# Decoder layer: causal self-attention, latent cross-attention and low-rank feed-forward, batches in pairs

A Trainium2 kernel in raw Bass, and a series of changes to it. Each change is traced through the code, then its result is given.

The kernel handles 16 batches as 8 pairs in nine pipelined bodies: body 0, a hardware loop for bodies 1 to 6, then bodies 7 and 8; each body has 12 groups. The tensor engine makes the cross-attention scores in units of 125 keys, the scalar engine writes their exponentials into `p_ring` (8 slots), and `sums` multiplies them with the latents into `pv_ps`. The softmax denominators are summed into `acc` by GpSimd for batches 0 to 14 and by the vector engine for batch 15, and step `DN` adds them over the keys. The row maxima go through the three `mx_ps` banks, and the other steps share the two `mi_ps` banks. Every engine except GpSimd takes its steps from `steps_of`, and semaphore counts order the engines among themselves.

## The inputs

The reference program's inputs, by name, type and shape:

~~~text
x: float32 [16, 56, 512]
ctx_4096: float32 [16, 1500, 512]
L0_attn_wq: float32 [512, 512]
L0_attn_wk: float32 [512, 128]
L0_attn_wv: float32 [512, 128]
L0_attn_wo: float32 [512, 512]
L0_xattn_Wq_d: float32 [512, 64]
L0_xattn_W_qk: float32 [64, 512]
L0_xattn_Wkv_d: float32 [512, 32]
L0_xattn_Wv_u: float32 [32, 512]
L0_ffn_gate: float32 [8, 16]
L0_ffn_kernel: float32 [512, 512]
L0_ffn_bias: float32 [512]
L0_ffn_lora_A: float32 [16, 32, 512]
L0_ffn_lora_B: float32 [16, 512, 32]
L0_ffn_lora_A_shared: float32 [32, 512]
L0_ffn_lora_B_shared: float32 [512, 32]
~~~

## The kernel

This version passes the check below. Parts that the changes do not touch are left out, as marked.

~~~python
from contextlib import ExitStack
import concourse.bass as bass
from concourse import mybir
F32 = mybir.dt.float32
F32R = mybir.dt.float32r
ALU = mybir.AluOpType
ACT = mybir.ActivationFunctionType
AX = mybir.AxisListType
B, S, D = 16, 56, 512
PAIRS = B // 2
SLOT = 64
CH = D // 128
G, R, HD = 8, 4, 16
H, L = 16, 32
LQ = D // 8
NK = 1500
KT = NK // 4
KC = 125
KG = KT // KC
HN = H * S
HALF = HN // 2
ROWT = HN // 128
KP = NK // 3
PIECES = ROWT * 3
RANK, NL = 32, 16
EPS = 1e-5
NEG = -1e30
PR = 8
STB = 2
MXB = 3
GROUPS = 2 * KG
ADDS = 4 * KG - 1
LOOP_BODIES = 2
FIRST_LOOPED, LAST_LOOPED = 1, 6
IDENT_MADE, MASKS_MADE, PADS_MADE, ALL_MADE = 2, 6, 10, 12
PIECES_IN = [3, 2, 4, 3, 0, 0, 0, 3, 4, 1, 3, 0]
STEPS = [
    [("Ah", "a"), ("M", 2), ("L0", "n"), ("M", 1), ("A", "a"), ("AS", "a"), ("N0", "n")],
    [("CT", "a"), ("M", 1), ("T1", "n")],
    [("K", "n"), ("M", 1), ("Qh", "n"), ("M", 3), ("Q1", "n")],
    [("M", 1), ("S0", "n"), ("S1", "n"), ("S2", "n"), ("S3", "n"), ("SM0", "n"), ("NM", "m"), ("SM1", "n")],
    [("SE0", "n"), ("Ah", "b"), ("MT", "m"), ("A", "b"), ("SE1", "n"), ("V", "n"), ("SN0", "n")],
    [("CT", "b"), ("AS", "b"), ("SN1", "n")],
    [("P0", "n"), ("M", 1), ("P1", "n"), ("M", 1), ("P2", "n"), ("P3", "n"), ("XC", "f"), ("M", 1)],
    [("O1", "n"), ("M", 3), ("Y", "f")],
    [("DN", "f"), ("Wh", "n"), ("M", 1), ("W1", "n"), ("M", 1), ("DT", "f"), ("N1", "n")],
    [("YT", "f"), ("T2", "n"), ("M", 2), ("CQ", "n"), ("H", "n"), ("N2", "f")],
    [("NM", "o"), ("T3", "f")],
    [("MT", "o"), ("F1", "f"), ("Fh", "f"), ("F2", "f")],
]
BANK = {"Ah": (1, 0), "A": (1, 0), "CT": (1, 0), "MT": (0, 1), "T1": 1, "K": 1, "Qh": 0, "Q1": 0,
        "S0": 1, "S1": 0, "S2": 1, "S3": 0, "V": 0, "P0": 1, "P1": 0, "P2": 1, "P3": 0, "O1": 0, "Y": 1,
        "DN": 1, "Wh": 0, "W1": 0, "DT": 1, "YT": 1, "T2": 0, "CQ": 0, "H": 1, "T3": 0,
        "F1": 0, "Fh": 1, "F2": 1}
def steps_of(i, g):
    done = sum(PIECES_IN[g // GROUPS * GROUPS:g + 1])
    done += sum(w for h in range(g // GROUPS * GROUPS, g) for name, w in STEPS[h] if name == "M")
    for name, w in STEPS[g]:
        if name == "M":
            if 2 * i + g // GROUPS < B:
                yield name, range(done, done + w)
            done += w
            continue
        n = {"n": i + 1, "f": i - 1, "a": 2 * i + 1, "b": 2 * i + 2, "m": 2 * i, "o": 2 * i + 1}[w]
        if 0 <= n < (PAIRS if w in "nf" else B):
            yield name, n
def pieces_within(g):
    done = sum(PIECES_IN[g // GROUPS * GROUPS:g])
    done += sum(w for h in range(g // GROUPS * GROUPS, g) for name, w in STEPS[h] if name == "M")
    return range(done, done + PIECES_IN[g])
def decoder_layer(nc, x, ctx_t, wq, wk, wv, wo, wq_d, w_qk, wkv_d, wv_u, gate_t, kern, bias,
                  lora_a, lora_b, lora_as, lora_bs, out):
    with ExitStack() as stack:
        rates = {}
        def sb(name, shape, dt=F32):
            return stack.enter_context(nc.sbuf_tensor(name, shape, dt))
        def bank(name):
            return stack.enter_context(nc.psum_tensor(name, [128, 512], F32))
        def sem(name, per_pair):
            s = stack.enter_context(nc.semaphore(name))
            rates[s.name] = per_pair * LOOP_BODIES
            return s
        ctx_sb = sb("ctx_sb", [128, 2, CH, NK])
        wq_sb = sb("wq_sb", [128, CH, D])
# ... lines 85 to 144 left out
        a_eff = nc.dram_tensor("a_eff", [PAIRS, D, RANK], F32).ap()
        b_eff = nc.dram_tensor("b_eff", [PAIRS, RANK, D], F32).ap()
# ... lines 147 to 170 left out
        ln = [sem("ln0", 3), sem("ln1", 4), sem("ln2", 5)]
        ln_eps = [sem(f"ln_eps{n}", 1) for n in range(3)]
        x3_base = sem("x3_base", 1)
        ln_pow = [sem(f"ln_pow{n}", 1) for n in range(3)]
        st_done = sem("st_done", 48)
        exp_done = sem("exp_done", 48)
        pv_done = sem("pv_done", 12)
        ox_sb = sem("ox_sb", 4)
        acc_done = sem("acc_done", 4 * ADDS)
        mx_done = sem("mx_done", 2 * PIECES)
        red_done = sem("red_done", 2 * PIECES)
        nm_step = sem("nm_step", 2 * 3)
        ps = {}
        for name in BANK:
            if name[-1] == "h":
                continue
            ps[name] = sem("ps_" + name, 2 if name in ("A", "CT", "MT") else 1)
        t1_sb = sem("t1_sb", 1)
        k_sb = sem("k_sb", 2)
# ... lines 190 to 204 left out
        ct_sb = sem("ct_sb", 2)
        mt_sb = sem("mt_sb", 2)
        yu_sb = sem("yu_sb", 1)
        dn_sb = sem("dn_sb", 1)
        r_sb = sem("r_sb", 1)
        t3_sb = sem("t3_sb", 1)
        f1_sb = sem("f1_sb", 1)
        f2_sb = sem("f2_sb", 1)
        def step_bank(name, n):
            b = BANK[name]
            return mi_ps[b[n % 2] if isinstance(b, tuple) else b]
        def lora_bank(q):
            return [*st_ps, *mx_ps, pv_ps][q % 6]
        block = stack.enter_context(nc.Block())
        def counter(at):
            def due(s, count):
                assert count > 0
                return count if at[0] is None else at[0] * rates[s.name] + count
            return due
        def run_bodies(eng, at, body):
            body(0)
            with eng.Fori(0, (LAST_LOOPED - FIRST_LOOPED + 1) // LOOP_BODIES) as rnd:
                at[0] = rnd
                for i in range(FIRST_LOOPED, FIRST_LOOPED + LOOP_BODIES):
                    body(i)
                at[0] = None
            for i in range(LAST_LOOPED + 1, PAIRS + 1):
                body(i)
        @block.sync
        def _(sp):
# ... lines 235 to 237 left out
            def pair_index(n):
                return n if at[0] is None else at[0] * LOOP_BODIES + n
            def batch_index(b):
                return b if at[0] is None else at[0] * (2 * LOOP_BODIES) + b
            def load_x(n):
                if n >= 2:
                    sp.wait_ge(ln[1], due(ln[1], 4 * (n - 2) + 1))
                for h in range(2):
                    dma(x_sb[h * SLOT:h * SLOT + S, n % 2, :], x[pair_index(n), h]).then_inc(x_in[n % 2], 16)
            def load_ctx(b):
                if b >= 2:
                    sp.wait_ge(ps["A"], due(ps["A"], b - 1))
                dma(ctx_sb[:, b % 2, :, :],
                    ctx_t[batch_index(b)].rearrange("(p c) k -> p c k", c=CH)).then_inc(ctx_in[b % 2], 16)
            def load_ab(n):
                dma(a_sb[:, :, 0:RANK],
                    a_eff[pair_index(n)].rearrange("(c p) r -> p c r", p=128)).then_inc(ab_in, 16)
                dma(b_sb[0:RANK, :], b_eff[pair_index(n)]).then_inc(ab_in, 16)
            def spread_ct(b):
                for part, dst in ((0, 0), (1, L), (0, 2 * L)):
                    if dst == 0:
                        sp.wait_ge(a_hi, due(a_hi, b + 1))
                    if dst == L:
                        sp.wait_ge(a_lo, due(a_lo, b + 1))
                    for t in range(4):
                        dma(c_st[dst:dst + L, b % 4, t * KT:(t + 1) * KT].bitcast(F32),
                            ct_hl[t * L:(t + 1) * L, part, :].bitcast(F32)).then_inc(cst_in[b % 4], 16)
            def spread_q(n):
                for part, dst in ((0, 0), (0, L), (1, 2 * L)):
                    if dst == 0:
                        sp.wait_ge(qh_hi, due(qh_hi, n + 1))
                    if part == 1:
                        sp.wait_ge(qh_lo, due(qh_lo, n + 1))
                    for t in range(4):
                        dma(q_st[dst:dst + L, n % 2, :, t * 4 * S:(t + 1) * 4 * S].bitcast(F32),
                            q_hl[t * L:(t + 1) * L, part, :, :].bitcast(F32)).then_inc(q_in[n % 2], 16)
            def spread_m(b):
                sp.wait_ge(mt_sb, due(mt_sb, b + 1))
                for part in range(2):
                    dma(q_st[96 + part:97 + part, b // 2 % 2, b % 2, :].bitcast(F32)
                        .rearrange("a (j p) -> a j p", p=128),
                        m_t[part * ROWT:(part + 1) * ROWT, :]).then_inc(m_in[b % 2], 16)
            def store_y(n):
                sp.wait_ge(f2_sb, due(f2_sb, n + 1))
                for h in range(2):
                    dma(out[pair_index(n), h], x3n[h * SLOT:h * SLOT + S, :]).then_inc(y_out, 16)
            sp.wait_ge(dve_c, due(dve_c, 1))
            load_x(0)
# ... lines 286 to 297 left out
            for half in range(2):
                dma(wqk_sb[half * LQ:(half + 1) * LQ, :], w_qk).then_inc(w_cross, 16)
            for t in range(4):
                dma(wvu_sb[t * L:(t + 1) * L, :], wv_u).then_inc(w_cross, 16)
# ... lines 302 to 304 left out
            dma(kern_sb[:, :, :], kern.rearrange("(c p) n -> p c n", p=128)).then_inc(w_ffn, 16)
            sp.wait_ge(pool_c, due(pool_c, PADS_MADE))
            dma(a_sb[:, :, RANK:2 * RANK], lora_as.rearrange("(c p) r -> p c r", p=128)).then_inc(w_ffn, 16)
            dma(b_sb[RANK:2 * RANK, :], lora_bs).then_inc(w_ffn, 16)
# ... lines 309 to 311 left out
            def body(i):
                if 2 * i + 2 < B:
                    load_x(i + 1)
                    load_ctx(2 * i + 2)
                for g in range(2 * GROUPS):
                    for name, n in steps_of(i, g):
                        if name == "A":
                            spread_ct(n)
                            if n % 2 and n + 2 < B:
                                load_ctx(n + 2)
                        elif name == "MT":
                            spread_m(n)
                        elif name == "Y":
                            load_ab(n)
                        elif name == "H":
                            spread_q(n)
                        elif name == "F2":
                            store_y(n)
            run_bodies(sp, at, body)
            sp.wait_ge(y_out, due(y_out, 32 * PAIRS + 16))
        @block.tensor
        def _(pe):
# ... lines 334 to 336 left out
            def four_transposes(bank_, src):
                for c in range(4):
                    last = pe.transpose(bank_[:, c * 128:(c + 1) * 128], src[:, c * 128:(c + 1) * 128], ident[:, :])
                return last
            def queries(o, heads):
                for r in heads:
                    for c in range(CH):
                        last = mm(o[:, r * 128:(r + 1) * 128], wq_sb[:, c, r * 128:(r + 1) * 128],
                                  xnt[:, c, :], start=(c == 0), stop=(c == CH - 1))
                return last
            def latents(o, slot, chunks):
                for c in chunks:
                    for t in range(4):
                        last = mm(o[t * L:(t + 1) * L, 0:KT], wkv_sb[:, c, :],
                                  ctx_sb[:, slot, c, t * KT:(t + 1) * KT], start=(c == 0), stop=(c == CH - 1))
                return last
            def step(name, n, i=0, g=0):
# ... lines 354 to 434 left out
                elif name == "Ah":
                    if n % 2 == 0 and n:
                        pe.wait_ge(s1_sb, due(s1_sb, 2 * n + 3))
                    pe.wait_ge(ctx_in[slot], due(ctx_in[slot], 16 * (n // 2 + 1)))
                    latents(o, slot, (0, 1))
                    return
# ... lines 441 to 446 left out
                elif name == "MT":
                    if n % 2 == 0 and n + 2 < B:
                        pe.wait_ge(s1_sb, due(s1_sb, 2 * n + 8))
                    if n == B - 2:
                        pe.wait_ge(ct_sb, due(ct_sb, B))
                    if n % 2 and n + 1 < B:
                        pe.wait_ge(qh_lo, due(qh_lo, n // 2 + 2))
                    pe.wait_ge(nm_step, due(nm_step, 3 * n + 3))
                    last = pe.transpose(o[0:2 * ROWT, 0:128],
                                        nm_hl[:, :, :].rearrange("p a j -> p (a j)").bitcast(F32), ident[:, :])
                elif name == "Y":
                    if n + 2 >= PAIRS:
                        pe.wait_ge(f2_sb, due(f2_sb, n))
                    pe.wait_ge(ox_sb, due(ox_sb, 4 * n + 4))
                    for h in range(H):
                        t, q = h % 4, h // 4
                        last = mm(o[t * 32:(t + 1) * 32, q * 2 * S:(q + 1) * 2 * S], wvu_sb[:, h * L:(h + 1) * L],
                                  ox[:, h, :, :].rearrange("p b s -> p (b s)"), start=True, stop=True)
                elif name == "DN":
                    pe.wait_ge(yu_sb, due(yu_sb, n + 1))
                    pe.wait_ge(acc_done, due(acc_done, 4 * ADDS * (n + 1)))
                    for t in range(4):
                        last = mm(o[t * L:(t + 1) * L, :], ones[0:KC, :], acc[:, slot, t:H:4, :], start=True, stop=True)
                elif name == "DT":
                    pe.wait_ge(dn_sb, due(dn_sb, n + 1))
                    last = four_transposes(o, den)
                elif name == "YT":
                    pe.wait_ge(r_sb, due(r_sb, n + 1))
                    pe.wait_ge(yu_sb, due(yu_sb, n + 1))
                    last = four_transposes(o, y_t[:, :, :].rearrange("p q s -> p (q s)"))
                elif name == "T3":
                    if n + 2 == PAIRS:
                        pe.wait_ge(mt_sb, due(mt_sb, B - 1))
                    pe.wait_ge(ln[2], due(ln[2], 5 * n + 5))
                    last = four_transposes(o, x3n)
                elif name == "F1":
                    pe.wait_ge(t3_sb, due(t3_sb, n + 1))
                    pe.wait_ge(ab_in, due(ab_in, 32 * (n + 1)))
# ... lines 485 to 493 left out
                elif name == "F2":
# ... lines 495 to 497 left out
                    last = mm(o[:, :], ax_t[:, :], b_sb[:, :], start=False, stop=True)
                last.then_inc(ps[name], 1)
            def scores(b, g, t):
                unit = b * 24 + g * 4 + t
                half, k = g // KG, g % KG
                if g == 0 and t == 0:
                    pe.wait_ge(m_in[b % 2], due(m_in[b % 2], 32 * (b // 2 + 1)))
                if unit >= STB:
                    pe.wait_ge(exp_done, due(exp_done, unit - STB + 1))
                mm(st_ps[unit % STB][0:KC, 0:HALF], c_st[:, b % 4, t * KT + k * KC:t * KT + (k + 1) * KC],
                   q_st[:, b // 2 % 2, b % 2, half * HALF:(half + 1) * HALF],
                   start=True, stop=True).then_inc(st_done, 1)
            def sums(b, g):
                half, k = g // KG, g % KG
                pe.wait_ge(exp_done, due(exp_done, b * 24 + g * 4 + 4))
                if g == 0:
                    pe.wait_ge(ct_sb, due(ct_sb, b + 1))
                if k == 0 and b * 2 + half:
                    pe.wait_ge(ox_sb, due(ox_sb, b * 2 + half))
                for t in range(4):
                    unit = b * 24 + g * 4 + t
                    last = mm(pv_ps[t * L:(t + 1) * L, 0:HALF], c_nat[:, b % 4, k, t * L:(t + 1) * L],
                              p_ring[:, unit % PR, :], start=(k == 0), stop=(k == KG - 1))
                last.then_inc(pv_done, 1)
            def maxima(b, p):
                j, k = p // 3, p % 3
                if p == 0:
                    pe.wait_ge(cst_in[b % 4], due(cst_in[b % 4], 16 * 12 * (b // 4 + 1)))
                    pe.wait_ge(q_in[b // 2 % 2], due(q_in[b // 2 % 2], 16 * 12 * (b // 4 + 1)))
                if b * PIECES + p >= MXB:
                    pe.wait_ge(red_done, due(red_done, b * PIECES + p - MXB + 1))
                mm(mx_ps[(b * PIECES + p) % MXB][:, 0:KP], q_st[0:96, b // 2 % 2, b % 2, j * 128:(j + 1) * 128],
                   c_st[0:96, b % 4, k * KP:(k + 1) * KP], start=True, stop=True).then_inc(mx_done, 1)
            def lora_factors(since, until):
                pe.wait_ge(raw_in, due(raw_in, 16 * 3))
                pe.wait_ge(dve_c, due(dve_c, 4))
                for q in range(since, until):
                    if q >= 6:
                        pe.wait_ge(lora_sb, due(lora_sb, q - 5))
                    mm(lora_bank(q)[0:64, :], gkron[:, :, :].rearrange("p i e -> p (i e)"),
                       lora_raw[q // 4][:, q % 4 * 512:(q % 4 + 1) * 512], start=True, stop=True)\
                        .then_inc(lora_ps, 1)
            pe.wait_ge(pool_c, due(pool_c, IDENT_MADE))
            step("T1", 0)
            pe.wait_ge(w_attn, due(w_attn, 16 * 4))
# ... lines 543 to 556 left out
            pe.wait_ge(w_cross, due(w_cross, 16 * 7))
            pe.wait_ge(pool_c, due(pool_c, PADS_MADE))
            for name in ("CQ", "H"):
                step(name, 0)
            pe.wait_ge(w_ffn, due(w_ffn, 16 * 3))
            pe.wait_ge(y_out, due(y_out, 16))
            pe.wait_ge(lora_sb, due(lora_sb, 8))
            pe.wait_ge(pool_c, due(pool_c, ALL_MADE))
            def body(i):
                for g in range(2 * GROUPS):
                    part, gg = g // GROUPS, g % GROUPS
                    bs, bm = 2 * i - 1 + part, 2 * i + part
                    todo = pieces_within(g) if bm < B else []
                    bl, gl = (bs, gg - 1) if gg else (bs - 1, GROUPS - 1)
                    for t in range(4):
                        if 0 <= bs < B:
                            scores(bs, gg, t)
                        for p in todo[t:t + 1]:
                            maxima(bm, p)
                        if t == 1 and 0 <= bl < B:
                            sums(bl, gl)
                    for name, n in steps_of(i, g):
                        step(name, n, i, g)
            run_bodies(pe, at, body)
        @block.scalar
        def _(act):
            at = [None]
            due = counter(at)
            def copy(dst, src, scale=1.0):
                return act.activation(dst, src, ACT.Copy, scale=scale)
            def step(name, n, i=0, g=0):
                if name == "XC":
                    act.wait_ge(ln[1], due(ln[1], 4 * n + 4))
                    if n + 2 >= PAIRS:
                        act.wait_ge(f2_sb, due(f2_sb, n))
                    copy(x3[:, :], x2_sb[:, n % 2, :]).then_inc(x3_base, 1)
                    return
                if name not in ("T1", "V", "Q1", "P0", "P1", "P2", "P3", "SE0", "SE1", "O1", "T2", "CQ", "H", "A",
                                "CT", "MT", "Y", "DN", "T3", "F1"):
                    return
                if name in ("SE0", "SE1"):
                    k = int(name[2])
                    rows = p1[:, k * 2 * G:(k + 1) * 2 * G, 0:S]
                    act.wait_ge(soft, due(soft, 4 * n + 2 * k + 2))
                    act.activation(rows, rows, ACT.Exp).then_inc(soft_e, 1)
                    return
                o = step_bank(name, n)
                act.wait_ge(ps[name], due(ps[name], n + 1))
                if name == "T1":
                    copy(xnt[:, :, :].rearrange("p c s -> p (c s)"), o[:, :]).then_inc(t1_sb, 1)
                elif name == "V":
                    for b in range(2):
# ... lines 609 to 615 left out
                elif name[0] == "P":
                    copy(p1t[:, :, int(name[1]), :], o[:, :].rearrange("p (g s) -> p g s", g=4)).then_inc(pt_sb, 1)
                elif name == "O1":
                    copy(qt[:, :, :].rearrange("p r (b s) -> p b r s", b=2),
                         o[:, :].rearrange("p (b r s) -> p b r s", b=2, r=R)).then_inc(o1_sb, 1)
                elif name == "T2":
                    copy(xnt[:, :, :].rearrange("p c s -> p (c s)"), o[:, :]).then_inc(t2_sb, 1)
                elif name == "CQ":
                    copy(cqt[:, :], o[:, 0:128]).then_inc(cq_sb, 1)
                elif name == "H":
                    if n >= 2:
                        act.wait_ge(st_done, due(st_done, 24 * (2 * n - 2)))
                    if n:
                        act.wait_ge(q_in[(n - 1) % 2], due(q_in[(n - 1) % 2], 16 * 12 * ((n - 1) // 2 + 1)))
                    copy(q_hl[:, 0, :, :].rearrange("p b (j s) -> p b j s", s=S),
                         o[:, 0:448].rearrange("p (j b s) -> p b j s", j=4, b=2)).then_inc(qh_hi, 1)
                elif name == "A":
                    if n:
                        act.wait_ge(a_lo, due(a_lo, n))
                    copy(ct_f[:, :], o[:, 0:KT]).then_inc(a_f, 1)
                elif name == "CT":
                    copy(c_nat[:, n % 4, :, :].rearrange("p k l -> p (k l)"), o[0:KC, 0:KG * 128])\
                        .then_inc(ct_sb, 1)
                elif name == "MT":
                    if n:
                        act.wait_ge(m_in[(n - 1) % 2], due(m_in[(n - 1) % 2], 32 * ((n - 1) // 2 + 1)))
                    copy(m_t[:, :], o[0:2 * ROWT, 0:128]).then_inc(mt_sb, 1)
                elif name == "Y":
                    copy(y_t[:, :, :].rearrange("p q (b s) -> p q b s", b=2)[:, :, :, 0:S],
                         o[:, 0:448].rearrange("p (q b s) -> p q b s", q=4, b=2)).then_inc(yu_sb, 1)
                elif name == "DN":
                    copy(den[:, :], o[:, :]).then_inc(dn_sb, 1)
                elif name == "T3":
                    copy(xnt[:, :, :].rearrange("p c s -> p (c s)"), o[:, :]).then_inc(t3_sb, 1)
                elif name == "F1":
                    copy(ax_t[0:2 * RANK, :], o[0:2 * RANK, 0:128]).then_inc(f1_sb, 1)
            def exponentials(b, g):
                half = g // KG
                for t in range(4):
                    unit = b * 24 + g * 4 + t
                    act.wait_ge(st_done, due(st_done, unit + 1))
                    old = unit - PR
                    if old >= 0:
                        act.wait_ge(pv_done, due(pv_done, old // 4 + 1))
                        act.wait_ge(acc_done, due(acc_done, old // 12 * ADDS + max(old % 12, 1)))
                    act.activation(p_ring[:, unit % PR, :], st_ps[unit % STB][0:KC, 0:HALF], ACT.Exp,
                                   scale=float(L) ** -0.5).then_inc(exp_done, 1)
            def out_of_sums(b, half):
                act.wait_ge(pv_done, due(pv_done, b * 6 + half * KG + KG))
                if b % 2 == 0 and half == 0 and b:
                    act.wait_ge(ps["Y"], due(ps["Y"], b // 2))
                copy(ox[:, half * 8:half * 8 + 8, b % 2, :],
                     pv_ps[:, 0:HALF].rearrange("p (h s) -> p h s", h=8)).then_inc(ox_sb, 1)
            act.wait_ge(dve_c, due(dve_c, 2))
            def lora_out(since, until):
                for q in range(since, until):
                    act.wait_ge(lora_ps, due(lora_ps, q + 1))
                    copy(lora_eff[q // 4][:, q % 4 * 512:(q % 4 + 1) * 512], lora_bank(q)[0:64, :])\
                        .then_inc(lora_sb, 1)
            for name in ("T1", "Q1", "SE0", "SE1", "A", "V", "CT"):
# ... lines 676 to 679 left out
            lora_out(6, 8)
            act.wait_ge(lora_sb, due(lora_sb, 8))
            for k, dst in enumerate((a_eff, b_eff)):
                act.dma_start(dst.rearrange("i (e f) r -> (i e) (f r)", e=8), lora_eff[k][:, 0:2048])\
                    .then_inc(eff_out, 16)
            for name in ("T2", "CQ", "H"):
                step(name, 0)
            act.wait_ge(eff_out, due(eff_out, 32))
            def body(i):
                for g in range(2 * GROUPS):
                    part, gg = g // GROUPS, g % GROUPS
                    bs = 2 * i - 1 + part
                    if 0 <= bs < B:
                        exponentials(bs, gg)
                    bl, gl = (bs, gg - 1) if gg else (bs - 1, GROUPS - 1)
                    if 0 <= bl < B and gl % KG == KG - 1:
                        out_of_sums(bl, gl // KG)
                    for name, n in steps_of(i, g):
                        step(name, n, i, g)
            run_bodies(act, at, body)
        @block.vector
        def _(ve):
            at = [None]
            due = counter(at)
            def statistics(which, n, src):
                s = ln[which]
                k = (3 * n, 4 * n + 1, 5 * n + 2)[which]
                ve.bn_stats(stats[:, which, 0:6], src).then_inc(s, 1)
                ve.wait_ge(s, due(s, k + 1))
                ve.tensor_copy(stats[:, which, 6:7], eps_col[:, :])
                ve.bn_aggr(mv[:, which, :], stats[:, which, 0:6]).then_inc(s, 1)
            def normalise(which, n, src, dst):
                ve.wait_ge(ln_pow[which], due(ln_pow[which], n + 1))
                ve.tensor_scalar(dst, src, mv[:, which, 0:1], rstd[:, which, 1:2], ALU.subtract, ALU.mult)\
                    .then_inc(ln[which], 1)
            def step(name, n, i=0, g=0):
# ... lines 716 to 720 left out
                if name == "L0":
                    ve.wait_ge(x_in[slot], due(x_in[slot], 32 * (n // 2 + 1)))
                    statistics(0, n, x_sb[:, slot, :])
                elif name == "N0":
# ... lines 725 to 758 left out
                elif name == "W1":
                    if n >= 2:
                        ve.wait_ge(x3_base, due(x3_base, n - 1))
                    ve.tensor_tensor(x2_sb[:, slot, :], o[:, :], x_sb[:, slot, :], ALU.add).then_inc(ln[1], 1)
                    ve.wait_ge(ln[1], due(ln[1], 4 * n + 1))
                    statistics(1, n, x2_sb[:, slot, :])
# ... lines 765 to 772 left out
                elif name == "YT":
# ... lines 774 to 779 left out
                    ve.wait_ge(x3_base, due(x3_base, n + 1))
                    ve.tensor_tensor(x3[:, :], x3n[:, :], x3[:, :], ALU.add).then_inc(ln[2], 1)
                    ve.wait_ge(ln[2], due(ln[2], 5 * n + 2))
                    statistics(2, n, x3[:, :])
                elif name == "F2":
                    ve.tensor_tensor(x3n[:, :], o[:, :], x3[:, :], ALU.add).then_inc(f2_sb, 1)
            def softmax(n, k):
                rows = p1[:, k * 2 * G:(k + 1) * 2 * G, 0:S]
                most = sm[:, 0, k * 2 * G:(k + 1) * 2 * G]
                ve.wait_ge(s1_sb, due(s1_sb, 4 * n + 2 * k + 2))
                ve.tensor_reduce(most, rows, AX.X, ALU.max).then_inc(soft, 1)
                ve.wait_ge(soft, due(soft, 4 * n + 2 * k + 1))
                ve.tensor_tensor(rows, rows, most.unsqueeze(2).to_broadcast([128, 2 * G, S]), ALU.subtract)\
                    .then_inc(soft, 1)
            def softmax_end(n, k):
                rows = p1[:, k * 2 * G:(k + 1) * 2 * G, 0:S]
                total, inverse = (sm[:, j, k * 2 * G:(k + 1) * 2 * G] for j in (1, 2))
                ve.wait_ge(soft_e, due(soft_e, 2 * n + k + 1))
                ve.tensor_reduce(total, rows, AX.X, ALU.add).then_inc(soft_n, 1)
                ve.wait_ge(soft_n, due(soft_n, 6 * n + 3 * k + 1))
                ve.reciprocal(inverse, total).then_inc(soft_n, 1)
                ve.wait_ge(soft_n, due(soft_n, 6 * n + 3 * k + 2))
                ve.tensor_tensor(rows, rows, inverse.unsqueeze(2).to_broadcast([128, 2 * G, S]), ALU.mult)\
                    .then_inc(soft_n, 1)
            def add_up_last():
                b = B - 1
                ve.wait_ge(acc_done, due(acc_done, 2 * b * ADDS))
                for half in range(2):
                    dst = acc[:, b // 2 % 2, half * 8:(half + 1) * 8, b % 2 * SLOT:b % 2 * SLOT + S]
                    for k in range(1, ADDS + 1):
                        unit = (b * 2 + half) * 12 + k
                        ve.wait_ge(exp_done, due(exp_done, unit + 1))
                        if k == 1:
                            first = p_ring[:, (unit - 1) % PR, :].rearrange("p (h s) -> p h s", s=S)
                        else:
                            ve.wait_ge(acc_done, due(acc_done, (b * 2 + half) * ADDS + k - 1))
                            first = dst
                        ve.tensor_tensor(dst, first, p_ring[:, unit % PR, :].rearrange("p (h s) -> p h s", s=S),
                                         ALU.add).then_inc(acc_done, 1)
            def reduce_piece(b, p):
                unit = b * PIECES + p
                ve.wait_ge(mx_done, due(mx_done, unit + 1))
                ve.tensor_reduce(mx_p[:, p:p + 1], mx_ps[unit % MXB][:, 0:KP], AX.X, ALU.max).then_inc(red_done, 1)
            def negated_maxima(b):
                ve.wait_ge(red_done, due(red_done, (b + 1) * PIECES))
                ve.tensor_reduce(nm[:, :], mx_p[:, :].rearrange("p (j k) -> p j k", k=3), AX.X, ALU.max, negate=True)\
                    .then_inc(nm_step, 1)
                ve.wait_ge(nm_step, due(nm_step, 3 * b + 1))
                if b:
                    ve.wait_ge(ps["MT"], due(ps["MT"], b))
                ve.tensor_copy(nm_hl[:, 0, :], nm[:, :]).then_inc(nm_step, 1)
                ve.wait_ge(nm_step, due(nm_step, 3 * b + 2))
                ve.tensor_tensor(nm_hl[:, 1, :], nm[:, :], nm_hl[:, 0, :].bitcast(F32), ALU.subtract)\
                    .then_inc(nm_step, 1)
# ... lines 834 to 838 left out
            step("N0", 0)
            ve.wait_ge(pool_c, due(pool_c, IDENT_MADE))
            ve.tensor_reduce(gmask[:, :], ident[:, :].rearrange("p (g d) -> p g d", d=HD), AX.X, ALU.add)
            ve.tensor_reduce(e8[:, :], ident[:, :].rearrange("p (a e) -> p e a", e=8), AX.X, ALU.add)\
                .then_inc(dve_c, 1)
            ve.wait_ge(dve_c, due(dve_c, 3))
            step("K", 0)
            ve.wait_ge(pool_c, due(pool_c, MASKS_MADE))
            for name in ("S0", "S1", "S2", "S3"):
                step(name, 0)
            ve.wait_ge(raw_in, due(raw_in, 16 * 3))
            ve.tensor_tensor(gkron[:, :, :], g8[:, :].unsqueeze(2).to_broadcast([128, PAIRS, 8]),
                             e8[:, :].unsqueeze(1).to_broadcast([128, PAIRS, 8]), ALU.mult).then_inc(dve_c, 1)
            for name in ("SM0", "SM1", "SN0", "SN1", "AS"):
                step(name, 0)
            for name in ("W1", "N1", "H"):
                step(name, 0)
            def body(i):
                if i == PAIRS:
                    add_up_last()
                for g in range(2 * GROUPS):
                    part, gg = g // GROUPS, g % GROUPS
                    bm = 2 * i + part
                    if bm < B:
                        for p in pieces_within(g):
                            reduce_piece(bm, p)
                    for name, n in steps_of(i, g):
                        step(name, n, i, g)
            run_bodies(ve, at, body)
        @block.gpsimd
        def _(po):
            at = [None]
            due = counter(at)
            def add_up(b, half, since=1, until=ADDS):
                if 0 <= b < B:
                    base = (b * 2 + half) * ADDS
                    dst = acc[:, b // 2 % 2, half * 8:(half + 1) * 8, b % 2 * SLOT:b % 2 * SLOT + S]
                for k in range(since, until + 1):
                    if 0 <= b < B:
                        unit = (b * 2 + half) * 12 + k
                        po.wait_ge(exp_done, due(exp_done, unit + 1))
                        if k == 1:
                            first = p_ring[:, (unit - 1) % PR, :].rearrange("p (h s) -> p h s", s=S)
                        else:
                            po.wait_ge(acc_done, due(acc_done, base + k - 1))
                            first = dst
                        po.tensor_tensor(dst, first, p_ring[:, unit % PR, :].rearrange("p (h s) -> p h s", s=S),
                                         ALU.add).then_inc(acc_done, 1)
            def power(which, n):
                if not 0 <= n < PAIRS:
                    return
                po.wait_ge(ln[which], due(ln[which], (3 * n + 2, 4 * n + 3, 5 * n + 4)[which]))
                po.tensor_tensor(rstd[:, which, 0:1], mv[:, which, 1:2], eps_col[:, :], ALU.add)\
                    .then_inc(ln_eps[which], 1)
                po.wait_ge(ln_eps[which], due(ln_eps[which], n + 1))
                po.tensor_tensor(rstd[:, which, 1:2], rstd[:, which, 0:1], minus_half[:, :], ALU.pow)\
                    .then_inc(ln_pow[which], 1)
            made = [0]
            def make(instruction):
                made[0] += 1
                instruction.then_inc(pool_c, 1)
                po.wait_ge(pool_c, due(pool_c, made[0]))
            make(po.memset(ident[:, :], 0.0))
            make(po.affine_select(out=ident[:, :], in_=ident[:, :], compare_op=ALU.not_equal, fill=1.0,
                                  base=0, pattern=[[-1, 128]], channel_multiplier=1))
            assert made[0] == IDENT_MADE
            po.wait_ge(dve_c, due(dve_c, 2))
            power(0, 0)
            make(po.memset(cmask[:, :], 0.0))
            for h in range(2):
                half_mask = cmask[h * SLOT:(h + 1) * SLOT, :]
                make(po.affine_select(out=half_mask, in_=half_mask, compare_op=ALU.is_ge, fill=NEG, base=0,
                                      pattern=[[-1, S]], channel_multiplier=1))
            make(po.memset(p1[:, :, S:SLOT], 0.0))
            assert made[0] == MASKS_MADE
            make(po.memset(ones[:, :], 1.0))
            make(po.memset(y_t[:, :, :], 0.0))
            make(po.memset(ax_t[64:96, :], 1.0))
            make(po.memset(b_sb[64:96, :], 0.0))
            assert made[0] == PADS_MADE
            make(po.memset(c_st[96:98, :, :].bitcast(F32), 1.0))
            power(1, 0)
            po.wait_ge(eff_out, due(eff_out, 32))
            make(po.memset(acc[:, :, :, :], 1.0))
            assert made[0] == ALL_MADE
            def body(i):
                power(0, i + 1)
                if i < PAIRS:
                    for half in range(2):
                        add_up(2 * i - 1, half)
                add_up(2 * i, 0)
                power(1, i + 1)
                add_up(2 * i, 1, until=3)
                power(2, i - 1)
                add_up(2 * i, 1, since=4)
            run_bodies(po, at, body)
def kernel(**inputs):
# ... lines 936 to 960 left out
    for name, value in arrays.items():
        value = np.ascontiguousarray(value)
        feed[f"in_{name}"] = value
        ins[name] = nc.dram_tensor(f"in_{name}", value.shape, mybir.dt.from_np(value.dtype), kind="ExternalInput").ap()
    out = nc.dram_tensor("out_y", (PAIRS, 2, S, D), F32, kind="ExternalOutput").ap()
# ... lines 966 to 969 left out
~~~

## The check

Each version is built for the chip and then run in the instruction-level simulator with its race detector on. The run must end, and the outputs must be finite and agree with the reference within bounds. A version can fail by a data race (a PSUM bank conflict among them), a semaphore race, a deadlock, NaN or inf, wrong values, a read of memory that it has not written, or a refusal by the build. The simulator fills memory that was never written with NaN and refuses most reads of bytes that still belong to an earlier tile.

## Change 1, to the kernel above

~~~diff
--- before.py
+++ after.py
@@ -32,7 +32,7 @@
 ADDS = 4 * KG - 1
 LOOP_BODIES = 2
 FIRST_LOOPED, LAST_LOOPED = 1, 6
-IDENT_MADE, MASKS_MADE, PADS_MADE, ALL_MADE = 2, 6, 10, 12
+IDENT_MADE, MASKS_MADE, PADS_MADE, ALL_MADE = 2, 6, 11, 13
 PIECES_IN = [3, 2, 4, 3, 0, 0, 0, 3, 4, 1, 3, 0]
 STEPS = [
     [("Ah", "a"), ("M", 2), ("L0", "n"), ("M", 1), ("A", "a"), ("AS", "a"), ("N0", "n")],
@@ -64,6 +64,7 @@
         n = {"n": i + 1, "f": i - 1, "a": 2 * i + 1, "b": 2 * i + 2, "m": 2 * i, "o": 2 * i + 1}[w]
         if 0 <= n < (PAIRS if w in "nf" else B):
             yield name, n
+LAST_STEPS = {6: ["XC"], 7: ["DN", "Y"], 8: ["DT"], 9: ["YT", "N2"], 10: ["T3"], 11: ["F1", "Fh", "F2"]}
 def pieces_within(g):
     done = sum(PIECES_IN[g // GROUPS * GROUPS:g])
     done += sum(w for h in range(g // GROUPS * GROUPS, g) for name, w in STEPS[h] if name == "M")
@@ -211,6 +212,8 @@
         f1_sb = sem("f1_sb", 1)
         f2_sb = sem("f2_sb", 1)
         def step_bank(name, n):
+            if n == PAIRS - 1 and name in ("DN", "DT"):
+                return mx_ps[int(name == "DT")]
             b = BANK[name]
             return mi_ps[b[n % 2] if isinstance(b, tuple) else b]
         def lora_bank(q):
@@ -462,6 +465,11 @@
                         t, q = h % 4, h // 4
                         last = mm(o[t * 32:(t + 1) * 32, q * 2 * S:(q + 1) * 2 * S], wvu_sb[:, h * L:(h + 1) * L],
                                   ox[:, h, :, :].rearrange("p b s -> p (b s)"), start=True, stop=True)
+                elif name == "DN" and n == PAIRS - 1:
+                    pe.wait_ge(acc_done, due(acc_done, 2 * ADDS * (B - 1)))
+                    for t in range(4):
+                        last = mm(o[t * L:(t + 1) * L, :].rearrange("p (q b s) -> p q b s", q=4, b=2)[:, :, 0, 0:S],
+                                  ones[0:KC, :], acc[:, slot, t:H:4, 0:S], start=True, stop=True)
                 elif name == "DN":
                     pe.wait_ge(yu_sb, due(yu_sb, n + 1))
                     pe.wait_ge(acc_done, due(acc_done, 4 * ADDS * (n + 1)))
@@ -519,6 +527,17 @@
                     last = mm(pv_ps[t * L:(t + 1) * L, 0:HALF], c_nat[:, b % 4, k, t * L:(t + 1) * L],
                               p_ring[:, unit % PR, :], start=(k == 0), stop=(k == KG - 1))
                 last.then_inc(pv_done, 1)
+            def last_counts(g):
+                b, half, k = B - 1, g // KG, g % KG
+                pe.wait_ge(exp_done, due(exp_done, b * 24 + g * 4 + 4))
+                if g == 0:
+                    pe.wait_ge(red_done, due(red_done, B * PIECES))
+                for u in range(4):
+                    ring = p_ring[:, (b * 24 + g * 4 + u) % PR, :].rearrange("p (q t s) -> p t q s", q=2, t=4)
+                    for t in range(4):
+                        cells = mx_ps[0][t * L:(t + 1) * L, :].rearrange("p (q b s) -> p q b s", q=4, b=2)
+                        mm(cells[:, half * 2:half * 2 + 2, 1, 0:S], ones[0:KC, :], ring[:, t, :, :],
+                           start=(k == 0 and u == 0), stop=(k == KG - 1 and u == 3))
             def maxima(b, p):
                 j, k = p // 3, p % 3
                 if p == 0:
@@ -573,6 +592,8 @@
                             scores(bs, gg, t)
                         for p in todo[t:t + 1]:
                             maxima(bm, p)
+                        if t == 1 and bl == B - 1:
+                            last_counts(gl)
                         if t == 1 and 0 <= bl < B:
                             sums(bl, gl)
                     for name, n in steps_of(i, g):
@@ -644,7 +665,8 @@
                     copy(y_t[:, :, :].rearrange("p q (b s) -> p q b s", b=2)[:, :, :, 0:S],
                          o[:, 0:448].rearrange("p (q b s) -> p q b s", q=4, b=2)).then_inc(yu_sb, 1)
                 elif name == "DN":
-                    copy(den[:, :], o[:, :]).then_inc(dn_sb, 1)
+                    copy(den[:, :].rearrange("p (q b s) -> p q b s", q=4, b=2)[:, :, :, 0:S],
+                         o[:, :].rearrange("p (q b s) -> p q b s", q=4, b=2)[:, :, :, 0:S]).then_inc(dn_sb, 1)
                 elif name == "T3":
                     copy(xnt[:, :, :].rearrange("p c s -> p (c s)"), o[:, :]).then_inc(t3_sb, 1)
                 elif name == "F1":
@@ -657,7 +679,8 @@
                     old = unit - PR
                     if old >= 0:
                         act.wait_ge(pv_done, due(pv_done, old // 4 + 1))
-                        act.wait_ge(acc_done, due(acc_done, old // 12 * ADDS + max(old % 12, 1)))
+                        if old < (B - 1) * 24:
+                            act.wait_ge(acc_done, due(acc_done, old // 12 * ADDS + max(old % 12, 1)))
                     act.activation(p_ring[:, unit % PR, :], st_ps[unit % STB][0:KC, 0:HALF], ACT.Exp,
                                    scale=float(L) ** -0.5).then_inc(exp_done, 1)
             def out_of_sums(b, half):
@@ -801,21 +824,6 @@
                 ve.wait_ge(soft_n, due(soft_n, 6 * n + 3 * k + 2))
                 ve.tensor_tensor(rows, rows, inverse.unsqueeze(2).to_broadcast([128, 2 * G, S]), ALU.mult)\
                     .then_inc(soft_n, 1)
-            def add_up_last():
-                b = B - 1
-                ve.wait_ge(acc_done, due(acc_done, 2 * b * ADDS))
-                for half in range(2):
-                    dst = acc[:, b // 2 % 2, half * 8:(half + 1) * 8, b % 2 * SLOT:b % 2 * SLOT + S]
-                    for k in range(1, ADDS + 1):
-                        unit = (b * 2 + half) * 12 + k
-                        ve.wait_ge(exp_done, due(exp_done, unit + 1))
-                        if k == 1:
-                            first = p_ring[:, (unit - 1) % PR, :].rearrange("p (h s) -> p h s", s=S)
-                        else:
-                            ve.wait_ge(acc_done, due(acc_done, (b * 2 + half) * ADDS + k - 1))
-                            first = dst
-                        ve.tensor_tensor(dst, first, p_ring[:, unit % PR, :].rearrange("p (h s) -> p h s", s=S),
-                                         ALU.add).then_inc(acc_done, 1)
             def reduce_piece(b, p):
                 unit = b * PIECES + p
                 ve.wait_ge(mx_done, due(mx_done, unit + 1))
@@ -854,8 +862,6 @@
             for name in ("W1", "N1", "H"):
                 step(name, 0)
             def body(i):
-                if i == PAIRS:
-                    add_up_last()
                 for g in range(2 * GROUPS):
                     part, gg = g // GROUPS, g % GROUPS
                     bm = 2 * i + part
@@ -915,6 +921,7 @@
             make(po.memset(y_t[:, :, :], 0.0))
             make(po.memset(ax_t[64:96, :], 1.0))
             make(po.memset(b_sb[64:96, :], 0.0))
+            make(po.memset(den[:, :], 1.0))
             assert made[0] == PADS_MADE
             make(po.memset(c_st[96:98, :, :].bitcast(F32), 1.0))
             power(1, 0)
~~~

The last batch's softmax denominators move from `add_up_last` on the vector engine to `last_counts`, which accumulates them on the tensor engine in `mx_ps[0]`, where the last pair's `DN` adds the other batch. Two things are to be checked: whether the counts in `mx_ps[0]` survive every later `start` in that bank, and whether each `p_ring` slot is overwritten only after all its readers, without the `acc_done` wait.

`last_counts` writes `mx_ps[0]` at columns 64 to 119 of each 128-column block: half 0 fills blocks 0 and 1 in groups 0 to 2, half 1 blocks 2 and 3 in groups 3 to 5, each `t` in its own 32-partition quadrant. Its first call waits `red_done` for 336, all reductions, and `todo` is empty in body 8. The later starts are those of half 1 and of `DN` (g 8, columns 0 to 55 of each block). Each comes after the earlier group's last matmul. The Trainium skill's PSUM page states that a start clears only written-bits and leaves unwritten bytes as they are, so the counts stay.

Slots are reused eight units later. For `old` below 360 the `acc_done` wait remains; its largest value is 29 * 11 + 11 = 330, which GpSimd's 15 batches supply. Units 360 to 375 are read by `last_counts`, then `sums`. The skill's TensorE page says matmuls complete in program order, so `pv_done` from `sums` covers both readers.

Verdict: it passes the check.

Result: the version passed the check.

## Change 2, on top of change 1

~~~diff
--- before.py
+++ after.py
@@ -53,6 +53,10 @@
         "DN": 1, "Wh": 0, "W1": 0, "DT": 1, "YT": 1, "T2": 0, "CQ": 0, "H": 1, "T3": 0,
         "F1": 0, "Fh": 1, "F2": 1}
 def steps_of(i, g):
+    if i == PAIRS:
+        for name in LAST_STEPS.get(g, []):
+            yield name, PAIRS - 1
+        return
     done = sum(PIECES_IN[g // GROUPS * GROUPS:g + 1])
     done += sum(w for h in range(g // GROUPS * GROUPS, g) for name, w in STEPS[h] if name == "M")
     for name, w in STEPS[g]:
@@ -65,6 +69,12 @@
         if 0 <= n < (PAIRS if w in "nf" else B):
             yield name, n
 LAST_STEPS = {6: ["XC"], 7: ["DN", "Y"], 8: ["DT"], 9: ["YT", "N2"], 10: ["T3"], 11: ["F1", "Fh", "F2"]}
+DVE_HALVES = [(B - 3, 1), (B - 2, 1), (B - 1, 0)]
+PE_HALF = (B - 1, 1)
+def pool_adds(b, half):
+    return ADDS * (b * 2 + half - sum(h < (b, half) for h in DVE_HALVES + [PE_HALF]))
+def dve_adds(b, half):
+    return ADDS * sum(h < (b, half) for h in DVE_HALVES)
 def pieces_within(g):
     done = sum(PIECES_IN[g // GROUPS * GROUPS:g])
     done += sum(w for h in range(g // GROUPS * GROUPS, g) for name, w in STEPS[h] if name == "M")
@@ -178,6 +188,7 @@
         pv_done = sem("pv_done", 12)
         ox_sb = sem("ox_sb", 4)
         acc_done = sem("acc_done", 4 * ADDS)
+        acc_dve = sem("acc_dve", 0)
         mx_done = sem("mx_done", 2 * PIECES)
         red_done = sem("red_done", 2 * PIECES)
         nm_step = sem("nm_step", 2 * 3)
@@ -465,11 +476,6 @@
                         t, q = h % 4, h // 4
                         last = mm(o[t * 32:(t + 1) * 32, q * 2 * S:(q + 1) * 2 * S], wvu_sb[:, h * L:(h + 1) * L],
                                   ox[:, h, :, :].rearrange("p b s -> p (b s)"), start=True, stop=True)
-                elif name == "DN" and n == PAIRS - 1:
-                    pe.wait_ge(acc_done, due(acc_done, 2 * ADDS * (B - 1)))
-                    for t in range(4):
-                        last = mm(o[t * L:(t + 1) * L, :].rearrange("p (q b s) -> p q b s", q=4, b=2)[:, :, 0, 0:S],
-                                  ones[0:KC, :], acc[:, slot, t:H:4, 0:S], start=True, stop=True)
                 elif name == "DN":
                     pe.wait_ge(yu_sb, due(yu_sb, n + 1))
                     pe.wait_ge(acc_done, due(acc_done, 4 * ADDS * (n + 1)))
@@ -527,10 +533,10 @@
                     last = mm(pv_ps[t * L:(t + 1) * L, 0:HALF], c_nat[:, b % 4, k, t * L:(t + 1) * L],
                               p_ring[:, unit % PR, :], start=(k == 0), stop=(k == KG - 1))
                 last.then_inc(pv_done, 1)
-            def last_counts(g):
-                b, half, k = B - 1, g // KG, g % KG
+            def last_counts(b, g):
+                half, k = g // KG, g % KG
                 pe.wait_ge(exp_done, due(exp_done, b * 24 + g * 4 + 4))
-                if g == 0:
+                if k == 0:
                     pe.wait_ge(red_done, due(red_done, B * PIECES))
                 for u in range(4):
                     ring = p_ring[:, (b * 24 + g * 4 + u) % PR, :].rearrange("p (q t s) -> p t q s", q=2, t=4)
@@ -592,8 +598,8 @@
                             scores(bs, gg, t)
                         for p in todo[t:t + 1]:
                             maxima(bm, p)
-                        if t == 1 and bl == B - 1:
-                            last_counts(gl)
+                        if t == 1 and (bl, gl // KG) == PE_HALF:
+                            last_counts(bl, gl)
                         if t == 1 and 0 <= bl < B:
                             sums(bl, gl)
                     for name, n in steps_of(i, g):
@@ -679,8 +685,11 @@
                     old = unit - PR
                     if old >= 0:
                         act.wait_ge(pv_done, due(pv_done, old // 4 + 1))
-                        if old < (B - 1) * 24:
-                            act.wait_ge(acc_done, due(acc_done, old // 12 * ADDS + max(old % 12, 1)))
+                        added = (old // 24, old // 12 % 2)
+                        if added in DVE_HALVES:
+                            act.wait_ge(acc_dve, due(acc_dve, dve_adds(*added) + max(old % 12, 1)))
+                        elif added != PE_HALF:
+                            act.wait_ge(acc_done, due(acc_done, pool_adds(*added) + max(old % 12, 1)))
                     act.activation(p_ring[:, unit % PR, :], st_ps[unit % STB][0:KC, 0:HALF], ACT.Exp,
                                    scale=float(L) ** -0.5).then_inc(exp_done, 1)
             def out_of_sums(b, half):
@@ -824,6 +833,22 @@
                 ve.wait_ge(soft_n, due(soft_n, 6 * n + 3 * k + 2))
                 ve.tensor_tensor(rows, rows, inverse.unsqueeze(2).to_broadcast([128, 2 * G, S]), ALU.mult)\
                     .then_inc(soft_n, 1)
+            def add_up(b, g):
+                half = g // KG
+                dst = acc[:, b // 2 % 2, half * 8:(half + 1) * 8, b % 2 * SLOT:b % 2 * SLOT + S]
+                for t in range(4):
+                    unit = b * 24 + g * 4 + t
+                    k = unit % 12
+                    if k == 0:
+                        continue
+                    ve.wait_ge(exp_done, due(exp_done, unit + 1))
+                    if k == 1:
+                        first = p_ring[:, (unit - 1) % PR, :].rearrange("p (h s) -> p h s", s=S)
+                    else:
+                        ve.wait_ge(acc_dve, due(acc_dve, dve_adds(b, half) + k - 1))
+                        first = dst
+                    ve.tensor_tensor(dst, first, p_ring[:, unit % PR, :].rearrange("p (h s) -> p h s", s=S),
+                                     ALU.add).then_inc(acc_dve, 1)
             def reduce_piece(b, p):
                 unit = b * PIECES + p
                 ve.wait_ge(mx_done, due(mx_done, unit + 1))
@@ -870,14 +895,19 @@
                             reduce_piece(bm, p)
                     for name, n in steps_of(i, g):
                         step(name, n, i, g)
+                    bl, gl = (bm - 1, gg - 1) if gg else (bm - 2, GROUPS - 1)
+                    if (bl, gl // KG) in DVE_HALVES:
+                        add_up(bl, gl)
             run_bodies(ve, at, body)
         @block.gpsimd
         def _(po):
             at = [None]
             due = counter(at)
             def add_up(b, half, since=1, until=ADDS):
+                if (b, half) in DVE_HALVES:
+                    return
                 if 0 <= b < B:
-                    base = (b * 2 + half) * ADDS
+                    base = pool_adds(b, half)
                     dst = acc[:, b // 2 % 2, half * 8:(half + 1) * 8, b % 2 * SLOT:b % 2 * SLOT + S]
                 for k in range(since, until + 1):
                     if 0 <= b < B:
~~~

The last pass takes its steps from `LAST_STEPS`, and the late denominator halves are split between the vector engine, counted by `acc_dve`, and `last_counts`, with one `DN` branch removed. Two things are to be checked: whether `pool_adds` and `dve_adds` match the increments that guard `p_ring`, and whether the last `DN` waits on `yu_sb` and `acc_done` counts reached before it and keeps the counts in `mx_ps[0]`.

The vector engine makes 11 adds for each of (13, 1), (14, 1) and (15, 0), and `dve_adds` gives the bases 0, 11 and 22. GpSimd takes 28 halves; `pool_adds(14, 0)` is 297, and `acc_done` ends at 308. The scalar engine's ring waits use these same bases, and `PE_HALF` is read by `last_counts` ahead of the `sums` that gives `pv_done`. The ring guard matches.

The last `DN` now takes the general branch, which begins with `pe.wait_ge(yu_sb, due(yu_sb, n + 1))`, a wait for 8. Pairs 0 to 6 gave 7. `LAST_STEPS` has `7: ["DN", "Y"]`, so the tensor engine issues `Y` only after `DN`. The scalar engine follows the same list: its `DN` copy waits `ps["DN"]` for 8, which this `DN` would give, and its `Y` copy, the eighth `yu_sb`, comes after. Each engine waits for the other.

Two faults lie behind that wait and are never reached: `acc_done` is asked for 352, above 308, and the matmuls write all 512 columns of `mx_ps[0]`, over the counts.

Verdict: it deadlocks.

Result: the version deadlocked.

~~~text
DeadlockException: Deadlock detected!
simulate(): machine quiescent with 12 timeline(s) still parked — deadlock:
  Core 0: PE waits for ACT, ACT waits for PE.
  The program has branches, so an instruction said to be still to come may never run.
  Core 0: PE is stuck at I-2753 (EventSemaphore, just before kernel.py:483): yu_sb (Sem190) is 7 and must be >= 8. ACT I-4309 (Activation, kernel.py:613) would add 1, but comes 1 instruction after I-4307, where ACT is stuck.
  Core 0: ACT is stuck at I-4307 (Activation, kernel.py:613): ps_DN (Sem161) is 7 and must be >= 8. PE I-2757 (Matmult, kernel.py:483) would add 1, but comes 4 instructions after I-2753, where PE is stuck.
[cut]
~~~

## Change 3, on top of change 1

~~~diff
--- before.py
+++ after.py
@@ -53,6 +53,10 @@
         "DN": 1, "Wh": 0, "W1": 0, "DT": 1, "YT": 1, "T2": 0, "CQ": 0, "H": 1, "T3": 0,
         "F1": 0, "Fh": 1, "F2": 1}
 def steps_of(i, g):
+    if i == PAIRS:
+        for name in LAST_STEPS.get(g, []):
+            yield name, PAIRS - 1
+        return
     done = sum(PIECES_IN[g // GROUPS * GROUPS:g + 1])
     done += sum(w for h in range(g // GROUPS * GROUPS, g) for name, w in STEPS[h] if name == "M")
     for name, w in STEPS[g]:
~~~

For `i == PAIRS`, `steps_of` now yields the steps listed in `LAST_STEPS`, which puts `DN` of the last pair ahead of `Y`. Two things are to be checked: whether `LAST_STEPS` holds every step that the last pair still needs on each engine, in an order that meets its data dependences, and whether `DN` follows all of `last_counts` and waits only on counts reachable before `Y`.

In the version it starts from, body 8 keeps only the entries marked `"f"`, with n = 7; every other index is past its limit. These are `XC`, `Y`, `DN`, `DT`, `YT`, `N2`, `T3`, `F1`, `Fh` and `F2`. `LAST_STEPS` holds the same ten in the same order, except that `DN` stands ahead of `Y` at g 7. `DT` still follows `DN` and waits `dn_sb` for 8; `YT` still follows `Y` and waits `yu_sb` for 8. `DN` writes `mx_ps[0]` and `Y` writes `mi_ps[1]`, so the swapped steps share no bank.

At g 6 of body 8, `bs` is 16 and `gg` is 0, so `last_counts(5)` runs there, one group ahead of `DN`. The branch for `n == PAIRS - 1` waits only `acc_done` for 2 * 11 * 15 = 330. GpSimd finishes that count in body 7, from `exp_done` up to 360 and `power(2, 6)`; neither needs `Y` of pair 7. `Y` itself waits `ox_sb` for 32, whose last increment the scalar engine issues at g 6, before its `DN` copy. No wait points forward.

Verdict: it passes the check.

Result: the version passed the check.

## Change 4, to the kernel above

~~~diff
--- before.py
+++ after.py
@@ -177,6 +177,7 @@
         pv_done = sem("pv_done", 12)
         ox_sb = sem("ox_sb", 4)
         acc_done = sem("acc_done", 4 * ADDS)
+        acc_dve = sem("acc_dve", 0)
         mx_done = sem("mx_done", 2 * PIECES)
         red_done = sem("red_done", 2 * PIECES)
         nm_step = sem("nm_step", 2 * 3)
@@ -211,6 +212,8 @@
         f1_sb = sem("f1_sb", 1)
         f2_sb = sem("f2_sb", 1)
         def step_bank(name, n):
+            if n == PAIRS - 1 and name in ("DN", "DT"):
+                return mx_ps[int(name == "DT")]
             b = BANK[name]
             return mi_ps[b[n % 2] if isinstance(b, tuple) else b]
         def lora_bank(q):
~~~

The change declares a semaphore `acc_dve` that nothing uses and makes `step_bank` return `mx_ps[0]` and `mx_ps[1]` for the last pair's `DN` and `DT`. Two things are to be checked: whether every `reduce_piece` read of those two banks is ordered before `DN` and `DT` write them, and whether the remaining steps in `mi_ps[1]` are still ordered by their own waits.

The 336 maxima units use `mx_ps[unit % MXB]`, so units 333 and 334 are the last in banks 0 and 1. `reduce_piece` increments `red_done` after each read, and `negated_maxima(15)` waits for all 336 before its three increments of `nm_step`. `MT` of batch 15, in body 7, waits `nm_step` for 3 * 15 + 3 = 48. The tensor engine issues `DN` and `DT` of pair 7 in body 8, behind that wait, and `todo` is empty there. Both banks have been read out when they are written. The scalar engine's `o = step_bank(name, n)` finds `DN` in bank 0, and `DT` waits `dn_sb` for 8.

In body 8 `mi_ps[1]` keeps the last pair's `Y`, `YT`, `Fh` and `F2`. `Y` waits `f2_sb` for 7, the read of pair 6's `F2`. `YT` waits `yu_sb` for 8 itself, the scalar engine's copy of `Y`. `Fh` and `F2` follow `T3`, which waits `ln[2]` for 40, the normalisation that comes after `YT`'s add and statistics. None of these waits relied on `DN` or `DT` standing between. `acc_dve` has no user.

Verdict: it passes the check.

Result: the version passed the check.
